# A change to a kernel

A Trainium2 kernel in raw Bass. Each change is traced through the code before it is run; then its result is given, and at the end why.

## The kernel

This version passes the check below. Parts that the changes do not touch are left out, as marked.

~~~python
from contextlib import ExitStack
import numpy as np
import concourse.bass as bass
from concourse import mybir
ALU = mybir.AluOpType
ACT = mybir.ActivationFunctionType
AXX = mybir.AxisListType.X
F32 = mybir.dt.float32
F16 = mybir.dt.float16
BF16 = mybir.dt.bfloat16
P = 128
C = 64
B = 32
HB = B // 2
SIDE = 16
HW = SIDE * SIDE
COLS = HB * HW
TW = 512
TILES = COLS // TW
PADW = SIDE + 1
# ... lines 21 to 27 left out
E = 16
HID = 128
SEG = [(0, 7), (7, 7), (14, 2)]
XSCALE = 2.0 ** 10
LAYOUT = {
    "conv0": dict(ident=128, dw0_w=9, dw0_s=1, dw0_b=1, f0_w1=256, f0_s1=1, f0_b1=1, f0_w2=64, f0_s2=1,
                  f0_b2=1),
    "attn": dict(wq=128, wk=128, wv=128, scale=128, pos=128, toep=16 * 128, dwc_b=1, proj=128, proj_b=1,
# ... lines 36 to 58 left out
def tile_of(ap, t):
    return ap[:, bass.ds(t * TW, TW)]
def padded(ap, t, dy, dx):
    off = (1 + dy) * PADW + 1 + dx
    v = ap[:, bass.ds(t * (2 * PADI) + off, 2 * PADI)]
    return v.rearrange("p (a r c) -> p a r c", a=2, r=PADW)[:, :, 0:SIDE, 0:SIDE]
def conv_ffn_stage(nc, m, layer, out, stats=None):
# ... lines 66 to 69 left out
    DVE_TAPS = range(1, 6)
    PE_TAPS = range(6, 9)
    with ExitStack() as c:
        def sb(name, shape, dt=F32):
            return c.enter_context(nc.sbuf_tensor(f"L{layer}_{name}", shape, dt))
        sem = c.enter_context(StageSemaphores(nc, f"L{layer}"))
        taps = sb("taps", [P, 9])
        diag = sb("diag", [P, len(PE_TAPS), P])
        acc = sb("acc", [P, 2, 2 * PADW * SIDE])
        hid = sb("hid", [P, 2, 2, TW])
        branch = sb("branch", [P, 2, TW])
        if layer == 0:
            xin = sb("xin", [P, COLS])
        taps_ready, diag_ready = sem("taps_ready"), sem("diag_ready")
        x_landed = [sem(f"x_landed{g}") for g in range(4)]
        pad_zeroed, pad_ready = sem("pad_zeroed"), sem("pad_ready")
        acc_ready, tap_step = sem("acc_ready"), sem("tap_step")
        conv_done, y_ready, up_done, hid_ready = sem("conv_done"), sem("y_ready"), sem("up_done"), sem("hid_ready")
        down_done, branch_ready, out_ready, stat_ready = (sem("down_done"), sem("branch_ready"),
                                                          sem("out_ready"), sem("stat_ready"))
# ... lines 90 to 95 left out
        def rows_of(t, q):
            off = (q // 3) * PADW + q % 3
            v = m.xpad[:, bass.ds(t * (2 * PADI) + off, 2 * PADI)].rearrange("p (r c) -> p r c", c=PADW)
            return v[:, 0:2 * SIDE + 1, 0:SIDE]
        def acc_rows(k):
            return acc[:, k, 0:(2 * SIDE + 1) * SIDE].rearrange("p (r c) -> p r c", c=SIDE)
        if layer == 0:
            @block.sync
            def _(sp):
                xd = m.x.rearrange("(h g b) c n -> g h c b n", h=2, b=4)
                for g in range(4):
                    if g == 0:
                        sp.dma_start(m.chunk["conv0"][:], m.dram["conv0"]).then_inc(m.conv0_landed, 16)
                    for h in range(2):
                        sp.dma_start(xin[C * h:C * h + C, g * 1024:(g + 1) * 1024].rearrange(
                            "p (b n) -> p b n", b=4), xd[g, h]).then_inc(x_landed[g], 16)
                for name, s in (("attn", m.attn_landed), ("rest", m.rest_landed)):
                    sp.dma_start(m.chunk[name][:], m.dram[name]).then_inc(s, 16)
                sp.dma_start(m.w12[:], m.dram["w12"]).then_inc(m.moe_landed, 16)
                sp.dma_start(m.w3[:], m.dram["w3"]).then_inc(m.moe_landed, 16)
        @block.gpsimd
        def _(pool):
            if layer == 0:
                pool.memset(m.xpad[:], 0.0).then_inc(pad_zeroed, 1)
                pool.wait_ge(pad_zeroed, 1)
                for g in range(4):
                    pool.wait_ge(x_landed[g], 32)
                    for a in range(2):
                        t = 2 * g + a
                        pool.tensor_copy(padded(m.xpad, t, 0, 0), images(xin[:, t * TW:(t + 1) * TW]))\
                            .then_inc(pad_ready, 1)
        @block.tensor
        def _(pe):
# ... lines 129 to 138 left out
            def up(i):
                for k in range(2):
                    t = 2 * i + k
                    pe.wait_ge(y_ready, t + 3)
                    for h in range(2):
                        pe.wait_ge(hid_ready, 2 * t + h + 1)
                        pe.matmul(m.bank[2 + 2 * k + h][:], w1[:, h * HID:(h + 1) * HID], tile_of(out, t),
                                  start=True, stop=True).then_inc(up_done, 1)
            def down(i):
                for k in range(2):
                    t = 2 * i + k
                    pe.wait_ge(branch_ready, t + 1)
                    for h in range(2):
                        pe.wait_ge(hid_ready, 2 * t + h + 5)
                        mm = pe.matmul(m.bank[6 + k][C * h:C * (h + 1), :], w2, hid[:, k, h, :],
                                       start=True, stop=True)
                    mm.then_inc(down_done, 1)
            pe.wait_ge(diag_ready, len(PE_TAPS))
            conv(0)
            with pe.Fori(0, PAIRS - 1) as i:
                up(i)
                conv(i + 1)
                down(i)
            up(PAIRS - 1)
            down(PAIRS - 1)
        @block.scalar
        def _(act):
            def first_tap(i):
                for k in range(2):
# ... lines 168 to 171 left out
                    act.activation(acc_rows(k), rows_of(t, 0), ACT.Identity, bias=dw_b[:, 0:1],
                                   scale=taps[:, 0:1]).then_inc(acc_ready, 1)
            def hidden(i):
                for k in range(2):
                    t = 2 * i + k
                    act.wait_ge(down_done, t + 1)
                    for h in range(2):
                        act.wait_ge(up_done, 2 * t + h + 1)
                        act.activation(hid[:, k, h, :], m.bank[2 + 2 * k + h][:], ACT.Relu, bias=b1[:, 0:1],
                                       scale=s1[:, 0:1]).then_inc(hid_ready, 1)
            def ffn_out(i):
                for k in range(2):
                    t = 2 * i + k
                    act.wait_ge(down_done, t + 3)
                    act.wait_ge(out_ready, t + 1)
                    act.activation(branch[:, k, :], m.bank[6 + k][:], ACT.Identity, bias=b2[:, 0:1],
                                   scale=s2[:, 0:1]).then_inc(branch_ready, 1)
            act.sem_inc(hid_ready, 4)
# ... lines 190 to 196 left out
            with act.Fori(0, PAIRS - 1) as i:
                first_tap(i + 1)
                hidden(i)
                ffn_out(i)
            hidden(PAIRS - 1)
            ffn_out(PAIRS - 1)
        @block.vector
        def _(dve):
            def conv(i):
                N = 2 * len(DVE_TAPS)
                for n, q in enumerate(DVE_TAPS):
                    for k in range(2):
                        t = 2 * i + k
                        if n == 0:
                            dve.wait_ge(acc_ready, t + 1)
                        else:
                            dve.wait_ge(tap_step, N * i + 2 * (n - 1) + k + 1)
                        dve.scalar_tensor_tensor(acc_rows(k), rows_of(t, q), taps[:, q:q + 1], acc_rows(k),
                                                 ALU.mult, ALU.add).then_inc(tap_step, 1)
                for k in range(2):
                    t = 2 * i + k
                    dve.wait_ge(conv_done, t + 1)
                    dve.wait_ge(tap_step, N * i + N - 1 + k)
                    a = acc[:, k, :].rearrange("p (a r c) -> p a r c", a=2, r=PADW)[:, :, 0:SIDE, :]
                    dve.tensor_tensor(images(tile_of(out, t)), images(m.bank[k][:]), a, ALU.add).then_inc(y_ready, 1)
            def finish(i):
                for k in range(2):
                    t = 2 * i + k
                    dve.wait_ge(branch_ready, t + 3)
                    y = tile_of(out, t)
                    dve.tensor_tensor(y, branch[:, k, :], y, ALU.add).then_inc(out_ready, 1)
                for k in range(2):
                    t = 2 * i + k
                    if stats is not None:
                        dve.wait_ge(out_ready, t + 3)
                        for a in range(2):
                            o = out[:, bass.ds(t * TW + a * HW, HW)]
                            dve.bn_stats(stats[:, bass.ds(t * 2 + a, 1), :], o).then_inc(stat_ready, 1)
            dve.sem_inc(y_ready, 2)
            dve.sem_inc(down_done, 2)
# ... lines 237 to 249 left out
            with dve.Fori(0, PAIRS - 1) as i:
# ... lines 251 to 259 left out
def attention_stage(nc, m, x2):
# ... lines 261 to 265 left out
    with ExitStack() as c:
        def sb(name, shape, dt=F32):
            return c.enter_context(nc.sbuf_tensor(f"att_{name}", shape, dt))
        sem = c.enter_context(StageSemaphores(nc, "att"))
# ... lines 270 to 291 left out
        s = {n: sem(n) for n in names}
        block = c.enter_context(nc.Block())
        bank = m.bank
# ... lines 295 to 298 left out
        def _(pool):
# ... lines 300 to 306 left out
            def windows(i):
                pool.wait_ge(s["qkv_done"], 6 * i + 1)
                for u in range(U):
                    k, w = u // NWIN, u % NWIN
                    pool.tensor_copy(region(xw[:, u, :], w // 3, w % 3, True),
                                     region(tile_of(x2, 2 * i + k), w // 3, w % 3, False))\
                        .then_inc(s["xw_ready"], 1)
            def add_up(i):
                for u in range(U):
# ... lines 316 to 320 left out
                    pool.tensor_tensor(padded(m.xpad, 2 * i + k, 0, 0)[:, :, r0:r0 + nr, c0:c0 + ncol],
                                       region(proj[:, u * P:(u + 1) * P], w // 3, w % 3, True),
                                       region(tile_of(x2, 2 * i + k), w // 3, w % 3, False), ALU.add)\
                        .then_inc(s["out_ready"], 1)
            windows(0)
            with pool.Fori(0, TILES // 2 - 1) as i:
# ... lines 327 to 330 left out
        def _(pe):
# ... lines 332 to 415 left out
            with pe.Fori(0, TILES // 2 - 1) as i:
# ... lines 417 to 419 left out
        def _(act):
# ... lines 421 to 425 left out
            act.activation(sc[:, 0, :], p["scale"], ACT.Abs).then_inc(s["act_ready0"], 1)
            act.wait_ge(s["act_ready0"], 1)
            act.activation(sc[:, 1, :], sc[:, 0, :], ACT.Exp, scale=-1.0).then_inc(s["act_ready0"], 1)
            act.wait_ge(s["act_ready0"], 2)
            act.activation(sc[:, 2, :], sc[:, 1, :], ACT.Ln, bias=1.0).then_inc(s["act_ready0"], 1)
            act.activation(sc[:, 3, :], p["scale"], ACT.Relu).then_inc(s["act_ready0"], 1)
# ... lines 432 to 468 left out
            def iteration(i, last):
                for g in range(6):
# ... lines 471 to 484 left out
                    elif g == 5:
# ... lines 486 to 508 left out
            with act.Fori(0, TILES // 2 - 1) as i:
# ... lines 510 to 512 left out
        def _(dve):
# ... lines 514 to 529 left out
            def over3(ap):
                return ap.unsqueeze(1).broadcast_to([P, 3, P])
            def grouped(ap):
                return ap.rearrange("p z (n c) -> p (z n) c", c=C)
# ... lines 534 to 549 left out
            def normalise(i, g):
# ... lines 551 to 560 left out
                dve.tensor_tensor(grouped(kq[:, g % 2]), grouped(cube[:]),
                                  factor[:, 1, :].unsqueeze(2).broadcast_to([P, 12, C]), ALU.mult)\
                   .then_inc(s["kq_ready"], 1)
            def mask_kv(i, n):
# ... lines 565 to 567 left out
                dve.tensor_tensor(kvm[:, n % 3, :, 0:P], b[:, 0:2 * P].rearrange("p (a n) -> p a n", a=2),
                                  p["headmask"].unsqueeze(1).broadcast_to([P, 2, P]), ALU.mult)
                dve.tensor_tensor(kvm[:, n % 3, :, P:YW],
                                  b[:, 2 * P:KVW].unsqueeze(2).broadcast_to([P, 2, 2 * NH]),
                                  p["headind"].unsqueeze(1).broadcast_to([P, 2, 2 * NH]), ALU.mult)\
                   .then_inc(s["kvm_ready"], 1)
            def divide(i, g):
# ... lines 575 to 582 left out
                dve.tensor_tensor(ysum[:, 3 * g:3 * g + 3, :].rearrange("p u (n d) -> p u n d", d=HD),
                                  ps[:, :, 0:P].rearrange("p u (n d) -> p u n d", d=HD),
                                  den[:, 1].unsqueeze(3).broadcast_to([P, 3, 2 * NH, HD]), ALU.mult)\
# ... lines 586 to 589 left out
            with dve.Fori(0, TILES // 2) as i:
# ... lines 591 to 614 left out
def weight_scale_stage(nc, m):
    p = m.par
    with ExitStack() as c:
        sem = c.enter_context(StageSemaphores(nc, "ws"))
        top = c.enter_context(nc.sbuf_tensor("ws_top", [P, 4], F32))
        ones = c.enter_context(nc.sbuf_tensor("ws_ones", [1, P], F32))
        step, turned, spread = sem("step"), sem("turned"), sem("spread")
# ... lines 622 to 629 left out
        def _(dve):
# ... lines 631 to 645 left out
            dve.tensor_scalar(m.unscale[:], m.wscale[:], 2.0 ** -12 / XSCALE, None, ALU.mult).then_inc(step, 1)
# ... lines 647 to 649 left out
def whiten_stage(nc, m):
    p = m.par
    with ExitStack() as c:
        def sb(name, shape, dt=F32):
            return c.enter_context(nc.sbuf_tensor(f"wh_{name}", shape, dt))
        sem = c.enter_context(StageSemaphores(nc, "wh"))
# ... lines 656 to 665 left out
        xc = sb("xc", [P, 2, TW])
        xt = sb("xt", [P, 2, TW])
        zero = sb("zero", [P, P])
        gram = sb("gram", [P, P])
        half = sb("half", [P, C])
# ... lines 671 to 674 left out
        rest = sb("rest", [P, 4, TW])
# ... lines 676 to 680 left out
        s = {n: sem(n) for n in names}
        block = c.enter_context(nc.Block())
        bank = m.bank
        @block.tensor
        def _(pe):
# ... lines 686 to 700 left out
            with pe.Fori(0, TILES // 2) as i:
# ... lines 702 to 729 left out
            with pe.Fori(0, TILES // 4) as i:
                for k in range(4):
# ... lines 732 to 734 left out
                    pe.matmul(bank[k + 1][:], wP[:], tile_of(m.xn, t), start=True, stop=True)\
                      .then_inc(s["app_done"], 1)
        @block.scalar
        def _(act):
# ... lines 739 to 748 left out
            with act.Fori(0, TILES // 2) as i:
# ... lines 750 to 754 left out
            with act.Fori(0, HB // 4) as i:
                for k in range(4):
                    n = 4 * i + k
                    act.activation(m.xn[:, bass.ds(n * HW, HW)], m.xa[:, bass.ds(n * HW, HW)], ACT.Identity,
                                   scale=a[:, bass.ds(n, 1)], bias=b[:, bass.ds(n, 1)]).then_inc(s["x_ready"], 1)
            act.wait_ge(s["gate_ready"], 1)
            with act.Fori(0, TILES // 4) as i:
                for k in range(4):
                    t = 4 * i + k
                    act.wait_ge(s["out_ready"], t + 1)
                    for q in range(2):
                        n = 2 * t + q
                        act.activation(rest[:, k, q * HW:(q + 1) * HW], m.xa[:, bass.ds(n * HW, HW)], ACT.Identity,
                                       scale=ga[:, bass.ds(n, 1)], bias=gb[:, bass.ds(n, 1)])\
                           .then_inc(s["rest_ready"], 1)
        @block.vector
        def _(dve):
# ... lines 772 to 806 left out
            def over16(v):
                return v.unsqueeze(2).broadcast_to([HB, 2, HD])
# ... lines 809 to 825 left out
            with dve.Fori(0, TILES // 2) as i:
                for k in range(2):
                    t = 2 * i + k
                    dve.wait_ge(s["xt_done"], t + 1)
                    for q in range(2):
                        n = 2 * t + q
                        dve.tensor_scalar(xc[:, k, q * HW:(q + 1) * HW], m.xa[:, bass.ds(n * HW, HW)],
                                          a[:, bass.ds(n, 1)], bc[:, bass.ds(n, 1)], ALU.mult, ALU.add)\
# ... lines 834 to 847 left out
            link(dve.tensor_tensor(half[:], pw[:, 3, 0:C], pw[:, 3, C:P], ALU.add))
            link(dve.tensor_tensor(sigma[:].rearrange("p (h n) -> p h n", h=2),
                                   half[:].unsqueeze(1).broadcast_to([P, 2, C]),
# ... lines 851 to 871 left out
            with dve.Fori(0, TILES // 4) as i:
                for k in range(4):
# ... lines 874 to 876 left out
                    dve.tensor_tensor(tile_of(m.xa, t), bank[k + 1][:], rest[:, k, :], ALU.add)\
                       .then_inc(s["out_ready"], 1)
def layer_norm_stage(nc, m, prefix, out_tile, scale=None):
    p = m.par
    R = 8
    with ExitStack() as c:
        sem = c.enter_context(StageSemaphores(nc, prefix))
        sq = c.enter_context(nc.sbuf_tensor(f"{prefix}_sq", [P, 4, TW], F32))
        std = c.enter_context(nc.sbuf_tensor(f"{prefix}_std", [P, 2, TW], F32))
        s = {n: sem(n) for n in ("warm", "zeroed", "centred", "sq_ready", "copied", "var_done", "std_ready",
                                 "unscaled", "inv_ready", "spread_done", "xn_ready")}
        block = c.enter_context(nc.Block())
        bank = m.bank
# ... lines 890 to 892 left out
        def _(pe):
            for i in range(GROUPS):
                for k in range(4):
# ... lines 896 to 899 left out
                    pe.matmul(bank[k][:], p["center"], tile_of(m.xa, t), start=True, stop=True)\
# ... lines 901 to 929 left out
        def _(dve):
            dve.memset(std[:], 0.0).then_inc(s["zeroed"], 1)
            for i in range(GROUPS):
# ... lines 933 to 939 left out
                if scale is not None:
                    inverse.then_inc(s["unscaled"], 1)
                    dve.wait_ge(s["unscaled"], i + 1)
                    inverse = dve.tensor_scalar(std[0:R, i, :], std[0:R, i, :], scale, None, ALU.mult)
# ... lines 944 to 949 left out
def slice_attention_stage(nc, m):
    p = m.par
    LOG_NEG_LOG_EPS = float(np.log(-np.log(np.float32(1e-6)), dtype=np.float32))
    with ExitStack() as c:
        def sb(name, shape, dt=F32):
            return c.enter_context(nc.sbuf_tensor(f"sl_{name}", shape, dt))
        b_slice = sb("b_slice", [P, 1])
        xps = sb("xps", [P, 2, TW])
        temp = sb("temp", [P, TW])
        inv, logit = sb("inv", [P, 2, TW]), sb("logit", [P, 2, TW])
        negmax = sb("negmax", [P, 2, 2])
        ex = sb("ex", [P, 2, 2, TW])
        tot, f = sb("tot", [P, 2, 4]), sb("f", [P, 4, 4])
        xpt = sb("xpt", [P, 2, 4, 2 * P])
        et = sb("et", [P, 2, TW])
# ... lines 965 to 969 left out
        sem = c.enter_context(StageSemaphores(nc, "sl"))
        s = {n: sem(n) for n in names}
        block = c.enter_context(nc.Block())
        bank = m.bank
        R = 2 * HEADS
        XP, XT, TM, LG, ET, GT, OB = bank[0], bank[1], bank[2], bank[3:5], bank[5], bank[6], bank[7]
        def run(engine, step):
# ... lines 977 to 979 left out
            with engine.Fori(0, TILES // 2 - 2) as i:
# ... lines 981 to 987 left out
        def _(pe):
            def step(t, k, ahead, first, second, third):
                u = t + 1
                def project(h):
                    pe.wait_ge(s["xps_ready"], 2 * (t + 2) + h + 1)
                    pe.matmul(XP[:], p["w_x"][:, h * P:(h + 1) * P], tile_of(m.xn, t + 2),
# ... lines 994 to 1038 left out
                if second:
# ... lines 1040 to 1043 left out
                    for h in range(2):
                        pe.wait_ge(s["et_ready"], 2 * t + h + 2)
                        for b in range(2):
                            for q in (2 * b, 2 * b + 1):
                                mm = pe.matmul(GT[:, (2 * h + b) * P:(2 * h + b + 1) * P],
# ... lines 1049 to 1104 left out
        def _(dve):
# ... lines 1106 to 1111 left out
            def step(t, k, ahead, first, second, third):
# ... lines 1113 to 1143 left out
                def normaliser(j):
# ... lines 1145 to 1150 left out
                    elif j == 1:
                        ins = dve.tensor_tensor(f[:, 1, :], tot[:, k, :], f[:, 0, :], ALU.mult)
                    elif j == 2:
                        ins = dve.tensor_scalar(f[:, 1, :], f[:, 1, :], 1e-5, None, ALU.add)
                    elif j == 3:
                        ins = dve.reciprocal(f[:, 2, :], f[:, 1, :])
                    elif j == 4:
# ... lines 1158 to 1164 left out
                if third:
                    dve.wait_ge(s["o_done"], t + 2)
                    xa = tile_of(m.xa, t - 1)
                    dve.scalar_tensor_tensor(xa, OB[:], p["b_out"][:, 0:1], xa, ALU.add, ALU.add)\
# ... lines 1169 to 1173 left out
                if second:
# ... lines 1175 to 1177 left out
                    dve.tensor_tensor(gtm[:], GT[:].rearrange("p (n g) -> p n g", n=4),
                                      p["headmask"].unsqueeze(1).broadcast_to([P, 4, P]), ALU.mult)\
# ... lines 1180 to 1195 left out
                if second:
# ... lines 1197 to 1199 left out
                    dve.tensor_tensor(bm[:], OB[:].rearrange("p (n g) -> p n g", n=4),
                                      f[:, 3, :].unsqueeze(2).broadcast_to([P, 4, P]), ALU.mult)\
# ... lines 1202 to 1208 left out
def lstm_stage(nc, m):
    p = m.par
    STEPS = 8
    CH = STEPS * HB
    SC = 2.0 ** 12
    with ExitStack() as c:
        def sb(name, shape, dt=F32):
            return c.enter_context(nc.sbuf_tensor(f"ls_{name}", shape, dt))
        xn = m.xn_steps
        hs = sb("hs", [P, 2 * STEPS, HB])
        hx, unscale = sb("hx", [P, 2, STEPS, HB]), sb("unscale", [P, STEPS, HB])
        wscaled = sb("wscaled", [P, 2 * E * HID])
# ... lines 1221 to 1231 left out
        sem = c.enter_context(StageSemaphores(nc, "ls"))
        s = {n: sem(n) for n in names}
        block = c.enter_context(nc.Block())
        bank = m.bank
        xa_bt = m.xa[:].rearrange("p (b t) -> p b t", b=HB)
        @block.tensor
        def _(pe):
# ... lines 1239 to 1241 left out
            def prepare(chunk, b, part):
                two = bank[b][:, 0:2 * CH].rearrange("p (s g b) -> p s g b", s=STEPS, g=2)
                sel = p["gate_sel"][0:3, :].rearrange("p (s g b) -> p s g b", s=STEPS, g=3)
                x = xn[:, bass.ds(chunk * CH, CH)]
                if part == 0:
                    pe.matmul(two, bias[0:3, :], sel[:, :, 0:2, :], start=True, stop=False, skip_group_check=True)
                elif part < 3:
                    pe.matmul(two[:, :, part - 1, :], u[:, part - 1, :], x, start=False, stop=False,
                              skip_group_check=True)
                elif part == 3:
# ... lines 1252 to 1257 left out
            for part in range(5):
                prepare(0, 0, part)
            with pe.Fori(0, HW // (2 * STEPS)) as i:
                for b in range(2):
                    for q in range(STEPS):
# ... lines 1263 to 1265 left out
                        for part in range(3):
                            for g in range(3):
                                pe.matmul(ig[:, g, :] if g < 2 else o, vp[part][:, g, :], h1[:],
                                          start=False, stop=False, skip_group_check=True)
                        pe.wait_ge(s["h2_ready"], t + 1)
                        for g in range(3):
                            for part in range(2):
                                mm = pe.matmul(ig[:, g, :] if g < 2 else o, vp[part][:, g, :], h2[:],
                                               start=False, stop=(part == 1), skip_group_check=True)
# ... lines 1275 to 1279 left out
        def _(act):
            act.activation(tc[:, 0:1], p["ident"][:, 0:1], ACT.Tanh).then_inc(s["warm"], 1)
            with act.Fori(0, HW // (2 * STEPS)) as i:
# ... lines 1283 to 1294 left out
        def _(pool):
# ... lines 1296 to 1299 left out
            pool.tensor_copy(m.wp[0][:], scaled).then_inc(s["split_step"], 1)
            pool.wait_ge(s["split_step"], 2)
            pool.tensor_tensor(m.wp[1][:], scaled, m.wp[0][:], ALU.subtract).then_inc(s["split_step"], 1)
            pool.memset(unscale[:], 1.0 / SC).then_inc(s["split_step"], 1)
            pool.wait_ge(s["split_step"], 4)
            with pool.Fori(0, HW // (2 * STEPS)) as i:
                for b in range(2):
                    j = 2 * i + b
                    pool.wait_ge(s["h32_ready"], STEPS * (j + 1))
                    pool.tensor_tensor(hx[:, b], hs[:, STEPS * b:STEPS * (b + 1), :], unscale[:], ALU.mult)\
                        .then_inc(s["scaled"], 1)
                    pool.wait_ge(s["scaled"], j + 3)
                    x = xa_bt[:, :, bass.ds(STEPS * j, STEPS)]
                    pool.tensor_tensor(x, hx[:, b].rearrange("p s b -> p b s"), x, ALU.add).then_inc(s["out_ready"], 1)
        @block.vector
        def _(dve):
# ... lines 1316 to 1339 left out
            with dve.Fori(0, HW // (2 * STEPS)) as i:
# ... lines 1341 to 1363 left out
def sigmoid_attention_stage(nc, m):
    p = m.par
    with ExitStack() as c:
        def sb(name, shape, dt=F32):
            return c.enter_context(nc.sbuf_tensor(f"sg_{name}", shape, dt))
        sem = c.enter_context(StageSemaphores(nc, "sg"))
        x = sb("x", [P, 2, TW])
        qz = sb("qz", [P, 2, 2, TW])
        xt = sb("xt", [P, 2, TW])
        att = sb("att", [P, 4, TW])
        names = "zeroed warm x_ready q_done q_ready xt_done xt_ready s_done att_ready v_done out_ready".split()
        s = {n: sem(n) for n in names}
        block = c.enter_context(nc.Block())
        bank = m.bank
        SB = (6, 7, 3, 2)
        def run(engine, step):
            step(-1, 1, True, False)
            with engine.Fori(0, TILES // 2 - 1) as i:
# ... lines 1382 to 1386 left out
        def _(pool):
            pool.sem_inc(s["v_done"], 8)
            with pool.Fori(0, TILES // 2) as i:
                for k in range(2):
                    t = 2 * i + k
                    pool.wait_ge(s["v_done"], 4 * t + 4)
                    pool.tensor_copy(x[:, k, :], tile_of(m.xn, t)).then_inc(s["x_ready"], 1)
        @block.tensor
        def _(pe):
            def step(t, k, prepare, attend):
# ... lines 1397 to 1405 left out
                def values(n):
                    h, b = n // 2, n % 2
                    pe.wait_ge(s["att_ready"], 4 * t + n + 5)
                    for q in range(2):
                        mm = pe.matmul(bank[k][C * h:C * (h + 1), b * HW:(b + 1) * HW],
                                       xt[:, k, (2 * b + q) * P + C * h:(2 * b + q) * P + C * (h + 1)],
# ... lines 1412 to 1436 left out
        def _(act):
# ... lines 1438 to 1442 left out
            def step(t, k, prepare, attend):
# ... lines 1444 to 1451 left out
                if prepare:
                    act.wait_ge(s["q_done"], u + 1)
                    act.wait_ge(s["v_done"], 4 * u + 4)
                    for h in range(2):
                        r = slice(C * h, C * (h + 1))
# ... lines 1457 to 1462 left out
        def _(dve):
# ... lines 1464 to 1466 left out
            def step(t, k, prepare, attend):
# ... lines 1468 to 1472 left out
                if attend:
                    dve.wait_ge(s["v_done"], 4 * t + 4 + 8)
                    xa = tile_of(m.xa, t)
                    dve.tensor_tensor(xa, bank[k][:], xa, ALU.add).then_inc(s["out_ready"], 1)
            run(dve, step)
def route_stage(nc, m):
    p = m.par
    G = TILES * 4 * 2
    with ExitStack() as c:
        def sb(name, shape, dt=F32):
            return c.enter_context(nc.sbuf_tensor(f"ro_{name}", shape, dt))
        sem = c.enter_context(StageSemaphores(nc, "ro"))
        x1 = sb("x1", [P, 2, TW], F16)
        lg = sb("lg", [P, G, E])
        e, e2, pick = sb("e", [P, G, E]), sb("e2", [P, G, E]), sb("pick", [P, G, E])
        masks = sb("masks", [P, 2, G, E])
        top = sb("top", [P, 4, G])
        dt = sb("dt", [2 * E, TILES, TW])
        names = "warm x1_ready first_part parts_ready gate_done lg_ready exp_in e_ready step d_ready dt_done "\
                "dt_ready stored"
        s = {n: sem(n) for n in names.split()}
        block = c.enter_context(nc.Block())
        bank = m.bank
        @block.tensor
        def _(pe):
            for t in range(TILES):
                if t >= 2:
                    pe.wait_ge(s["lg_ready"], t - 1)
                for q in range(4):
                    mm = pe.matmul(bank[4 + t % 2][:, q * 2 * E:(q + 1) * 2 * E],
                                   m.xn[:, t * TW + q * P:t * TW + (q + 1) * P], p["gate_w"], start=True, stop=True)
                mm.then_inc(s["gate_done"], 1)
            pe.wait_ge(s["d_ready"], 1)
            for t in range(TILES):
                if t >= 2:
                    pe.wait_ge(s["dt_ready"], t - 1)
                for q in range(4):
                    g = 2 * (4 * t + q)
                    mm = pe.transpose(bank[6 + t % 2][0:2 * E, q * P:(q + 1) * P],
                                      e2[:, g:g + 2, :].rearrange("p g e -> p (g e)"), p["ident"])
                mm.then_inc(s["dt_done"], 1)
        @block.scalar
        def _(act):
            act.activation(top[:, 3, 0:1], p["ident"][:, 0:1], ACT.Exp).then_inc(s["warm"], 1)
            act.wait_ge(s["warm"], 1)
            for t in range(TILES):
                if t >= 2:
                    act.wait_ge(s["parts_ready"], 2 * (t - 1))
                act.activation(x1[:, t % 2, :], tile_of(m.xn, t), ACT.Copy).then_inc(s["x1_ready"], 1)
                act.wait_ge(s["x1_ready"], t + 1)
                for h in range(2):
                    act.activation(m.xs[h][0:C, t * TW:(t + 1) * TW], x1[C * h:C * (h + 1), t % 2, :], ACT.Copy)\
                       .then_inc(s["first_part"], 1)
                if t == TILES // 2:
                    act.wait_ge(s["exp_in"], 1)
                    act.activation(e[:], lg[:], ACT.Exp).then_inc(s["e_ready"], 1)
            for t in range(TILES):
                act.wait_ge(s["dt_done"], t + 1)
                act.activation(dt[:, t, :], bank[6 + t % 2][0:2 * E, :], ACT.Copy).then_inc(s["dt_ready"], 1)
        @block.sync
        def _(sp):
            for t in range(TILES):
                sp.wait_ge(s["dt_ready"], t + 1)
                sp.dma_start(m.route[:, :, t, :].rearrange("h e n -> (h e) n"), dt[:, t, :])\
                  .then_inc(s["stored"], 16)
            sp.wait_ge(s["stored"], 16 * TILES)
        @block.gpsimd
        def _(pool):
            for t in range(TILES):
                pool.wait_ge(s["x1_ready"], t + 1)
                for h in range(2):
                    r = slice(C * h, C * (h + 1))
                    pool.tensor_tensor(m.xs[h][C:P, t * TW:(t + 1) * TW], m.xn[r, t * TW:(t + 1) * TW],
                                       x1[r, t % 2, :], ALU.subtract).then_inc(s["parts_ready"], 1)
        @block.vector
        def _(dve):
            for t in range(TILES):
                dve.wait_ge(s["gate_done"], t + 1)
                for q in range(4):
                    ins = dve.scalar_tensor_tensor(lg[:, 8 * t + 2 * q:8 * t + 2 * q + 2, :].rearrange(
                        "p h e -> p (h e)"), bank[4 + t % 2][:, q * 2 * E:(q + 1) * 2 * E], 1.0 / XSCALE,
                        p["gate_b"], ALU.mult, ALU.add)
                ins.then_inc(s["lg_ready"], 1)
            count = [0]
            def link(ins):
                count[0] += 1
                ins.then_inc(s["step"], 1)
                dve.wait_ge(s["step"], count[0])
            def over(v):
                return v.unsqueeze(2).broadcast_to([P, G, E])
            idx = p["idx_w"][:, 0:E].unsqueeze(1).broadcast_to([P, G, E])
            dve.wait_ge(s["lg_ready"], TILES)
            link(dve.tensor_reduce(top[:, 0, :], lg[:], AXX, ALU.max))
            dve.tensor_tensor(lg[:], lg[:], over(top[:, 0, :]), ALU.subtract).then_inc(s["exp_in"], 1)
            def first_of(mask):
                link(dve.tensor_reduce(top[:, 2, :], pick[:], AXX, ALU.max))
                link(dve.tensor_tensor(mask, pick[:], over(top[:, 2, :]), ALU.is_equal))
            dve.wait_ge(s["exp_in"], 1)
            link(dve.tensor_scalar(pick[:], lg[:], 0.0, None, ALU.is_equal))
            link(dve.tensor_tensor(pick[:], pick[:], idx, ALU.mult))
            first_of(masks[:, 0])
            dve.wait_ge(s["e_ready"], 1)
            link(dve.scalar_tensor_tensor(e2[:], masks[:, 0], -2.0, e[:], ALU.mult, ALU.add))
            link(dve.tensor_reduce(top[:, 1, :], e2[:], AXX, ALU.max))
            link(dve.tensor_tensor(pick[:], e2[:], over(top[:, 1, :]), ALU.is_equal))
            link(dve.tensor_tensor(pick[:], pick[:], idx, ALU.mult))
            first_of(masks[:, 1])
            link(dve.tensor_tensor(pick[:], masks[:, 0], masks[:, 1], ALU.add))
            link(dve.tensor_tensor(e2[:], pick[:], e[:], ALU.mult))
            link(dve.tensor_reduce(top[:, 3, :], e2[:], AXX, ALU.add))
            link(dve.reciprocal(top[:, 0, :], top[:, 3, :]))
# ... lines 1584 to 1713 stand in the diff
        at = 0
        for name, n in cols.items():
            views[name] = m.chunk[chunk][:, at:at + n]
            at += n
    return views
def build(nc, x, dram, out):
    m = Mem()
    m.x, m.dram, m.out = x, dram, out
    with ExitStack() as c:
        m.chunk = {n: c.enter_context(nc.sbuf_tensor(f"par_{n}", [P, widths(n)], F32)) for n in LAYOUT}
        m.w12 = c.enter_context(nc.sbuf_tensor("w12", [P, 2 * E * HID], F32))
# ... lines 1725 to 1731 stand in the diff
        m.moe_landed = c.enter_context(nc.semaphore("moe_landed"))
        m.par = param_views(m)
        m.eps5 = m.par["eps5"]
        conv_ffn_stage(nc, m, 0, m.xa)
        m.wrange = c.enter_context(nc.sbuf_tensor("wrange", [P, 2], F32))
        attention_stage(nc, m, m.xa)
        m.stats = c.enter_context(nc.sbuf_tensor("stats", [P, HB, 6], F32))
        m.wscale = c.enter_context(nc.sbuf_tensor("wscale", [P, 1], F32))
        m.unscale = c.enter_context(nc.sbuf_tensor("unscale", [P, 1], F32))
        conv_ffn_stage(nc, m, 1, m.xa, m.stats)
        weight_scale_stage(nc, m)
        m.xn = m.xpad[:, 0:COLS]
        whiten_stage(nc, m)
        def normed(t):
            return tile_of(m.xn, t).rearrange("p (b t) -> p b t", b=2)
        layer_norm_stage(nc, m, "ln2", normed)
        slice_attention_stage(nc, m)
        m.wp = [c.enter_context(nc.sbuf_tensor(f"wp{q}", [P, 2 * E * HID], F16)) for q in range(2)]
        CH = 8 * HB
        with nc.sbuf_tensor("xn_steps", [P, COLS + CH], F32) as xn_steps:
            m.xn_steps = xn_steps
            def normed_by_step(t):
                return xn_steps[:, 0:COLS].rearrange("p (t b) -> p b t", b=HB)[:, 2 * t:2 * t + 2, :]
            layer_norm_stage(nc, m, "ln3", normed_by_step)
            lstm_stage(nc, m)
        layer_norm_stage(nc, m, "ln4", normed)
        sigmoid_attention_stage(nc, m)
        m.route = nc.dram_tensor("route", (2, E, TILES, TW), F32, kind="Internal").ap()
        m.xs = [c.enter_context(nc.sbuf_tensor(f"xs{h}", [P, COLS], F16)) for h in range(2)]
        layer_norm_stage(nc, m, "ln5", normed, XSCALE)
        route_stage(nc, m)
        expert_stage(nc, m)
def both(w, cols=None):
    o = np.zeros((2 * w.shape[0], 2 * w.shape[1]), w.dtype)
    o[:w.shape[0], :w.shape[1]] = w
    o[w.shape[0]:, w.shape[1]:] = w
    return o
def twice(v):
    return np.concatenate([v, v], 0)
def rows(v):
    return np.ascontiguousarray(np.broadcast_to(v[None, :], (P, v.size)))
def by_half(w):
    o = np.zeros((P, 2 * w.shape[1]), w.dtype)
    o[:C, :w.shape[1]] = w
    o[C:, w.shape[1]:] = w
    return o
def out_by_half(w):
    o = np.zeros((w.shape[0], 2 * P), w.dtype)
    o[:, :C] = w
    o[:, P + C:] = w
    return o
def padded_rows(a, n=P):
    o = np.zeros((n, a.shape[1]), a.dtype)
    o[:a.shape[0]] = a
    return o
def lay_out(v):
    f = np.float32
    q = {}
    for n in (0, 1):
        q[f"dw{n}_w"] = twice(v[f"L0_conv_dw{n}_w"].reshape(C, 9))
        q[f"dw{n}_s"] = twice(v[f"L0_conv_dw{n}_s"][:, None])
        q[f"dw{n}_b"] = twice(v[f"L0_conv_dw{n}_b"][:, None])
        q[f"f{n}_w1"] = by_half(v[f"L0_conv_f{n}_w1"][:, :, 0, 0].T)
        q[f"f{n}_s1"] = v[f"L0_conv_f{n}_s1"][:, None]
        q[f"f{n}_b1"] = v[f"L0_conv_f{n}_b1"][:, None]
        q[f"f{n}_w2"] = v[f"L0_conv_f{n}_w2"][:, :, 0, 0].T
        q[f"f{n}_s2"] = twice(v[f"L0_conv_f{n}_s2"][:, None])
        q[f"f{n}_b2"] = twice(v[f"L0_conv_f{n}_b2"][:, None])
    q["wq"] = both(v["L0_conv_wq"].T)
    q["wk"] = both(v["L0_conv_wkv"][:C].T)
    q["wv"] = both(v["L0_conv_wkv"][C:].T)
    q["scale"] = rows(np.tile(v["L0_conv_scale_p"].reshape(C), 2))
    pos = np.zeros((P, P), f)
    for a in range(2):
        for h in range(2):
            pos[SLOT * a:SLOT * a + WR * WR, C * h:C * h + C] = v["L0_conv_pos"][0]
    q["pos"] = pos
    toep = np.zeros((P, HD, P), f)
    w = v["L0_conv_dwc_w"][:, 0]
    for ro in range(WR):
# ... lines 1812 to 1828 left out
    same = (i[:, None] // C == i[None, :] // C).astype(f)
    q["mean"] = same / f(C)
    q["center"] = np.eye(P, dtype=f) - same / f(C)
    half = (i[:, None] // C == np.arange(8)[None, :] % 2)
    tile = np.arange(8)[None, :] // 2
    q["var_rows"] = np.concatenate([(half & (tile == k)) / f(C) for k in range(4)], 1).astype(f)
    q["spread"] = np.concatenate([padded_rows((half & (tile == k)).T.astype(f)) for k in range(4)], 1)
    q["pair"] = (i[:, None] // 2 == i[None, :] // 2).astype(f) / f(2)
    q["fold"] = (i[:, None] % C == i[None, :] % C).astype(f)
# ... lines 1838 to 1866 left out
    q["idx_w"] = rows(np.tile(np.arange(E, 0, -1), 2).astype(f))
# ... lines 1868 to 1872 left out
    w12 = np.stack([v["L3_ffn_w1"], v["L3_ffn_w2"]], 1).transpose(2, 0, 1, 3).reshape(C, 2 * E * HID)
    arrays["w12"] = twice(w12)
    arrays["w3"] = v["L3_ffn_w3"].transpose(1, 0, 2).reshape(HID, E * C)
# ... lines 1876 to 1881 left out
def kernel(**inputs):
# ... lines 1883 to 1886 left out
    arrays = {"in_x": v["x"].reshape(B, C, HW)}
# ... lines 1888 to 1890 left out
    out = nc.dram_tensor("out", (B, C, HW), F32, kind="ExternalOutput").ap()
    build(nc, aps["in_x"], {n[3:]: a for n, a in aps.items() if n != "in_x"}, out)
    r = run_bass_kernel_spmd(nc, [arrays], core_ids=[0])
    return r.results[0]["out"].reshape(B, C, SIDE, SIDE)
~~~

## The check

Each version is built for the chip and then run in the instruction-level simulator with its race detector on. The run must end, and the outputs must be finite and agree with the reference within bounds. A version can fail by a data race, a semaphore race, a deadlock, NaN or inf, wrong values, a read of memory that it has not written, or a refusal by the build. The simulator fills memory that was never written with NaN and refuses most reads of bytes that still belong to an earlier tile.

## Change 1, to the kernel above

~~~diff
--- before.py
+++ after.py
@@ -1584,130 +1584,134 @@
             dve.tensor_tensor(e2[:], e2[:], over(top[:, 0, :]), ALU.mult).then_inc(s["d_ready"], 1)
 def expert_stage(nc, m):
     p = m.par
+    GS = 4
+    NG = TILES * E // GS
+    GT = E // GS
     with ExitStack() as c:
         def sb(name, shape, dt=F32):
             return c.enter_context(nc.sbuf_tensor(f"ex_{name}", shape, dt))
         sem = c.enter_context(StageSemaphores(nc, "ex"))
-        d = sb("d", [P, 2, E, TW])
-        gated, hid = sb("gated", [P, 2, TW]), sb("hid", [P, 2, TW])
-        part, acc = sb("part", [P, 2, TW]), sb("acc", [P, 2, TW])
+        d = sb("d", [P, GT, GS, TW])
+        gated, hid = sb("gated", [P, 2, 2 * TW]), sb("hid", [P, 2 * GS, 2 * TW])
+        part, acc = sb("part", [P, 2, 2, TW]), sb("acc", [P, 2, TW])
         s = {n: sem(n) for n in ("warm", "up1_done", "up2_done", "gated_ready", "hid_ready", "down_done",
                                  "part_ready", "acc_ready")}
-        EQ = 4
-        d_landed = [[sem(f"d_landed{k}_{q}") for q in range(E // EQ)] for k in range(2)]
+        d_landed = [sem(f"d_landed{q}") for q in range(GT)]
         stored = [sem(f"stored{k}") for k in range(2)]
         block = c.enter_context(nc.Block())
-        bank = m.bank
-        N = 2 * E
+        wide = m.wide
+        def pair_of_up(G, j):
+            return wide[(2 * G + j) % 4]
+        def pair_of_down(G, r):
+            return wide[(2 * G + r) % 4]
         @block.sync
         def _(sp):
             od = m.out.rearrange("(h g b) c n -> g h c b n", h=2, b=2)
-            sp.sem_inc(stored[0], 1)
-            sp.sem_inc(stored[1], 1)
-            def load_dispatch(t, k):
-                for q in range(E // EQ):
-                    for h in range(2):
-                        src = m.route[h:h + 1, q * EQ:(q + 1) * EQ, bass.ds(t, 1), :].rearrange(
-                            "h e t n -> (h t) e n")
-                        sp.dma_start(d[C * h:C * (h + 1), k, q * EQ:(q + 1) * EQ], src.broadcast_to([C, EQ, TW]))\
-                          .then_inc(d_landed[k][q], 16)
-            def store(t, k):
-                sp.wait_ge(s["acc_ready"], E * (t + 1) + 2)
+            def load_dispatch(G):
+                t, q = G // GT, G % GT
+                if t:
+                    sp.wait_ge(s["part_ready"], 2 * (G - GT) + 2)
                 for h in range(2):
-                    sp.dma_start(od[bass.ds(t, 1), h].rearrange("g c b n -> (g c) b n"),
-                                 acc[C * h:C * (h + 1), k, :].rearrange("p (b n) -> p b n", b=2))\
-                      .then_inc(stored[k], 16)
+                    src = m.route[h:h + 1, q * GS:(q + 1) * GS, t:t + 1, :].rearrange("h e t n -> (h t) e n")
+                    sp.dma_start(d[C * h:C * (h + 1), q], src.broadcast_to([C, GS, TW])).then_inc(d_landed[q], 16)
+            def store(t):
+                sp.wait_ge(s["acc_ready"], E * (t + 1))
+                for h in range(2):
+                    sp.dma_start(od[t:t + 1, h].rearrange("g c b n -> (g c) b n"),
+                                 acc[C * h:C * (h + 1), t % 2, :].rearrange("p (b n) -> p b n", b=2))\
+                      .then_inc(stored[t % 2], 16)
+            for G in range(NG):
+                load_dispatch(G)
+                if G >= 2 * GT - 1 and G % GT == GT - 1:
+                    store(G // GT - 1)
+            store(TILES - 1)
             for k in range(2):
-                load_dispatch(k, k)
-            with sp.Fori(0, TILES // 2 - 1) as i:
-                for k in range(2):
-                    store(2 * i + k, k)
-                    load_dispatch(2 * i + k + 2, k)
-            for k in range(2):
-                store(TILES - 2 + k, k)
-            for k in range(2):
-                sp.wait_ge(stored[k], 32 * (TILES // 2) + 1)
+                sp.wait_ge(stored[k], 32 * (TILES // 2))
         @block.gpsimd
         def _(pool):
-            pool.sem_inc(s["acc_ready"], 2)
-            with pool.Fori(0, TILES // 2) as i:
-                for k in range(2):
-                    t = 2 * i + k
-                    pool.wait_ge(stored[k], 32 * i + 1)
-                    for e in range(E):
-                        pool.wait_ge(s["part_ready"], E * t + e + 3)
-                        if e:
-                            pool.wait_ge(s["acc_ready"], E * t + e + 2)
-                        pool.tensor_tensor(acc[:, k, :], part[:, e % 2, :],
-                                           acc[:, k, :] if e else tile_of(m.xa, t), ALU.add)\
-                            .then_inc(s["acc_ready"], 1)
+            for t in range(TILES):
+                if t >= 2:
+                    pool.wait_ge(stored[t % 2], 32 * (t // 2))
+                for e in range(E):
+                    pool.wait_ge(s["part_ready"], (t * E + e) // 2 + 1)
+                    if e:
+                        pool.wait_ge(s["acc_ready"], E * t + e)
+                    pool.tensor_tensor(acc[:, t % 2, :], part[:, (e // 2) % 2, e % 2, :],
+                                       acc[:, t % 2, :] if e else tile_of(m.xa, t), ALU.add)\
+                        .then_inc(s["acc_ready"], 1)
         @block.tensor
         def _(pe):
-            pe.sem_inc(s["down_done"], 1)
-            def up(t, n):
-                e, h = n // 2, n % 2
-                x = m.xs[h][:, bass.ds(t * TW, TW)]
-                for w in range(2):
-                    pe.wait_ge(s["gated_ready"] if w == 0 else s["hid_ready"], N * t + n + 1)
+            def up(G, j):
+                n, w = G * GS + j // 2, j % 2
+                t, e = n // E, n % E
+                if j < 2:
+                    if G:
+                        pe.wait_ge(s["hid_ready"] if w else s["gated_ready"], n)
+                elif j < 4:
+                    if G >= 2:
+                        pe.wait_ge(s["part_ready"], 2 * (G - 2) + (j - 2) + 1)
+                else:
+                    pe.wait_ge(s["hid_ready"] if w else s["gated_ready"], n - 1)
+                for h in range(2):
                     for q in range(2):
-                        mm = pe.matmul(bank[2 * w + n % 2][:], m.wp[q][:, (2 * e + w) * HID:(2 * e + w + 1) * HID],
-                                       x, start=(q == 0), stop=(q == 1))
-                    mm.then_inc(s["up1_done"] if w == 0 else s["up2_done"], 1)
-            def down(t, n):
-                e, h = n // 2, n % 2
-                pe.wait_ge(s["hid_ready"], N * t + n + 3)
-                if h == 0:
-                    pe.wait_ge(s["part_ready"], E * t + e + 1)
-                mm = pe.matmul(bank[4 + e % 2][C * h:C * (h + 1), :], m.w3[:, e * C:(e + 1) * C],
-                               hid[:, n % 2, :], start=True, stop=True)
+                        mm = pe.matmul(pair_of_up(G, j)[:, h * TW:(h + 1) * TW],
+                                       m.wp[q][:, (2 * e + w) * HID:(2 * e + w + 1) * HID],
+                                       m.xs[h][:, t * TW:(t + 1) * TW], start=(q == 0), stop=(q == 1))
+                mm.then_inc(s["up2_done"] if w else s["up1_done"], 1)
+            def down(G, r):
+                pe.wait_ge(s["gated_ready"], GS * (G + 1))
+                pe.wait_ge(s["hid_ready"], GS * (G + 1))
+                for n in range(G * GS + 2 * r, G * GS + 2 * r + 2):
+                    for h in range(2):
+                        mm = pe.matmul(pair_of_down(G, r)[C * h:C * (h + 1), n % 2 * TW:(n % 2 + 1) * TW],
+                                       m.w3[:, n % E * C:(n % E + 1) * C],
+                                       hid[:, n % (2 * GS), h * TW:(h + 1) * TW], start=True, stop=True)
                 mm.then_inc(s["down_done"], 1)
-            with pe.Fori(0, TILES // 2) as i:
-                for r in range(2 * N + 2):
-                    if r < 2 * N:
-                        up(2 * i + r // N, r % N)
-                    if r >= 2:
-                        down(2 * i + (r - 2) // N, (r - 2) % N)
+            for G in range(NG + 1):
+                if G < NG:
+                    for j in range(2 * GS):
+                        up(G, j)
+                if G:
+                    for r in range(2):
+                        down(G - 1, r)
         @block.scalar
         def _(act):
-            act.sem_inc(s["gated_ready"], 2)
             act.activation(gated[:, 0, 0:1], p["ident"][:, 0:1], ACT.Silu).then_inc(s["warm"], 1)
             act.wait_ge(s["warm"], 1)
-            with act.Fori(0, TILES // 2) as i:
-                for k in range(2):
-                    for n in range(N):
-                        r = N * (2 * i + k) + n
-                        act.wait_ge(s["up1_done"], r + 1)
-                        act.wait_ge(s["hid_ready"], r + 1)
-                        act.activation(gated[:, n % 2, :], bank[n % 2][:], ACT.Silu, scale=m.unscale[:, 0:1])\
-                           .then_inc(s["gated_ready"], 1)
+            for n in range(TILES * E):
+                act.wait_ge(s["up1_done"], n + 1)
+                if n >= 2:
+                    act.wait_ge(s["hid_ready"], n - 1)
+                act.activation(gated[:, n % 2, :], pair_of_up(n // GS, 2 * (n % GS))[:], ACT.Silu,
+                               scale=m.unscale[:, 0:1]).then_inc(s["gated_ready"], 1)
         @block.vector
         def _(dve):
-            dve.sem_inc(s["hid_ready"], 2)
-            dve.sem_inc(s["part_ready"], 2)
-            with dve.Fori(0, TILES // 2) as i:
-                for k in range(2):
-                    t = 2 * i + k
-                    def hidden(n):
-                        r = N * t + n
-                        dve.wait_ge(s["up2_done"], r + 1)
-                        dve.wait_ge(s["gated_ready"], r + 3)
-                        dve.wait_ge(s["down_done"], N * t + max(n - 1, 0) + 1)
-                        dve.tensor_tensor(hid[:, n % 2, :], bank[2 + n % 2][:], gated[:, n % 2, :], ALU.mult)\
-                           .then_inc(s["hid_ready"], 1)
-                    def gather(e):
-                        dve.wait_ge(s["down_done"], N * t + 2 * e + 3)
-                        dve.wait_ge(s["acc_ready"], E * t + e + 1)
-                        if e % EQ == 0:
-                            dve.wait_ge(d_landed[k][e // EQ], 32 * (i + 1))
-                        dve.scalar_tensor_tensor(part[:, e % 2, :], bank[4 + e % 2][:], m.unscale[:, 0:1], d[:, k, e, :],
-                                                 ALU.mult, ALU.mult)\
-                           .then_inc(s["part_ready"], 1)
-                    for e in range(E):
-                        hidden(2 * e)
-                        hidden(2 * e + 1)
-                        if e:
-                            gather(e - 1)
-                    gather(E - 1)
+            def hidden(n):
+                dve.wait_ge(s["up2_done"], n + 1)
+                dve.wait_ge(s["gated_ready"], n + 1)
+                if n >= 2 * GS:
+                    dve.wait_ge(s["down_done"], 2 * (n // GS - 1))
+                dve.tensor_tensor(hid[:, n % (2 * GS), :], pair_of_up(n // GS, 2 * (n % GS) + 1)[:], gated[:, n % 2, :],
+                                  ALU.mult).then_inc(s["hid_ready"], 1)
+            def weigh(G, r):
+                t = G // GT
+                dve.wait_ge(s["down_done"], 2 * G + r + 1)
+                if 2 * G + r >= 2:
+                    dve.wait_ge(s["acc_ready"], 2 * (2 * G + r - 1))
+                if r == 0:
+                    dve.wait_ge(d_landed[G % GT], 32 * (t + 1))
+                dve.scalar_tensor_tensor(part[:, r], pair_of_down(G, r)[:].rearrange("p (e n) -> p e n", e=2),
+                                         m.unscale[:, 0:1], d[:, G % GT, 2 * r:2 * r + 2, :], ALU.mult, ALU.mult)\
+                   .then_inc(s["part_ready"], 1)
+            for G in range(NG + 1):
+                if G >= 2:
+                    for r in range(2):
+                        weigh(G - 2, r)
+                if G < NG:
+                    for k in range(GS):
+                        hidden(G * GS + k)
+            for r in range(2):
+                weigh(NG - 1, r)
 def param_views(m):
     views = {}
     for chunk, cols in LAYOUT.items():
@@ -1725,7 +1729,8 @@
         m.w3 = c.enter_context(nc.sbuf_tensor("w3", [P, E * C], F32))
         m.xpad = c.enter_context(nc.sbuf_tensor("xpad", [P, (HB + 1) * PADI + 2 * PADW + 2], F32))
         m.xa = c.enter_context(nc.sbuf_tensor("xa", [P, COLS], F32))
-        m.bank = [c.enter_context(nc.psum_tensor(f"bank{k}", [P, TW], F32)) for k in range(8)]
+        m.wide = [c.enter_context(nc.psum_tensor(f"wide{k}", [P, 2 * TW], F32)) for k in range(4)]
+        m.bank = [m.wide[k // 2][:, k % 2 * TW:(k % 2 + 1) * TW] for k in range(8)]
         m.conv0_landed = c.enter_context(nc.semaphore("conv0_landed"))
         m.attn_landed = c.enter_context(nc.semaphore("attn_landed"))
         m.rest_landed = c.enter_context(nc.semaphore("rest_landed"))
~~~

### Trace

1. The diff, hunk by hunk.
 - `GS, NG, GT` are 4, 32 and 4, from `TILES` = 8 and `E` = 16.
 - `d` becomes [P,4,4,512], `gated` [P,2,1024], `hid` [P,8,1024], `part` [P,2,2,512]. `d_landed` becomes four semaphores.
 - `pair_of_up` and `pair_of_down` index the four two-bank tensors `wide`.
 - sync: loops are unrolled; loads wait on `part_ready`, stores on `acc_ready`.
 - gpsimd: unrolled; `part` is indexed by `(e // 2) % 2, e % 2`.
 - tensor: `up(G, j)` and `down(G, r)`, with `down(G - 1, r)` issued after all eight ups of G.
 - scalar and vector: one instruction per expert over 1024 columns; `weigh` handles two experts.
 - `build`: `m.wide` is four [P,1024] PSUM tensors, and `m.bank` is slices of them.

2. Allocation and operands. Each `wide` takes 4 KiB per partition, so four fill the 16 KiB of PSUM. `m.bank[k]` is a 512-column half, aligned to one bank, so earlier stages keep one bank per name. Each matmul in `up` writes `h * TW:(h + 1) * TW`, one bank. `down` writes `n % 2 * TW`, one bank, on 64 partitions chosen by h. The two `start=True` writes there touch different quadrants. ACT and DVE read 1024 columns across two banks; the Trainium skill's advanced-details page says one instruction may read several PSUM banks. In SBUF the stage goes from 80 KiB to 84 KiB; the full total cannot be formed because the parameter widths are partly left out, and the growth is small.

3. Dispatch loads. For G=4, t=1, q=0, the load waits `part_ready` ≥ 2·0+2 = 2, meaning both `weigh(0, r)` have read `d[:, 0]`. `weigh(4, 0)` then waits `d_landed[0]` ≥ 64. The second pair of DMAs on that semaphore is issued only after the first 32 was consumed, so no partial count can be mistaken. For the last, G=31 waits `part_ready` ≥ 56, which is `weigh(27, 1)`. These are ordered.

4. Stores and accumulation. `store(0)` follows the load of G=7 and waits `acc_ready` ≥ 16. Pool at t=2 waits `stored[0]` ≥ 32. `weigh` at index 2G+r=2 rewrites `part[:, 0]` and waits `acc_ready` ≥ 2, the two adds that read it. At index 63 it waits 124, the adds of index 61. Adds of one tile are chained by `pool.wait_ge(s["acc_ready"], E * t + e)`. This ring closes.

5. `hid` and `gated` slots. `hidden(8)` reuses slot 0 and waits `down_done` ≥ 2·(2−1) = 2, which is `down(0, 0)` and `down(0, 1)`, the readers of experts 0 to 3. `gated` slot n%2 is rewritten after `hid_ready` ≥ n−1, the read of n−2. Both hold.

6. PSUM reuse among ups, G=0. j=0..3 write wide0..3; j=4 is n=2 on wide0 and waits `gated_ready` ≥ 1, the Silu of n=0. j=7 is n=3 on wide3 and waits `hid_ready` ≥ 2, the product of n=1. For G=1, j=0 writes wide2, last holding `up(0, 6)` with n=3, and waits `gated_ready` ≥ 4. j=2 and j=3 write wide0 and wide1, last holding n=2, covered by the waits of j=0 and j=1. Ups against ups are ordered so far.

7. Where does `down(0, 0)` land, and what is in that pair? `pair_of_down(0, 0)` is `wide[0]`. It is issued after the ups of G=1. `pair_of_up(1, 6)` is `wide[(2 + 6) % 4]`, also `wide[0]`, holding the first projection of n=7. ACT reads it in the Silu of n=7, which raises `gated_ready` to 8. Likewise `down(0, 1)` goes to wide1, where `up(1, 7)` put the second projection of n=7, read by `hidden(7)`, which raises `hid_ready` to 8.

8. Does a wait in `down` cover that? Its lines are `pe.wait_ge(s["gated_ready"], GS * (G + 1))` and the same for `hid_ready`, with G=0 inside the call: both are 4. Values 8 would be needed. The last ups issued before it waited 6 on `gated_ready` (j=6, n−1) and 6 on `hid_ready` (j=7). So PE knows only that experts up to n=5 are consumed. Silu of n=7 itself waits `up1_done` ≥ 8 and `hid_ready` ≥ 6, neither of which depends on `down(0, 0)`. Nothing orders the ACT read of wide0 with the PE write into wide0. The same holds for the DVE read of wide1 and `down(0, 1)`. The PE also gets there early: after `up(1, 7)` its next waits are already met, so it overwrites columns 0 to 511 while Silu is starting. The PSUM page of the Trainium skill warns that a TensorE write and another engine's access in one bank and quadrant at once is a collision, not something the hardware arbitrates.

9. A middle trip, G=16. `down(15, r)` uses `wide[(30 + r) % 4]` = wide2, wide3; `up(16, 6)` and `up(16, 7)` use `wide[(32 + 6) % 4]` = wide2 and wide3. The waits are 64 while the reads of n=67 raise the counts to 68. It recurs each group. At G=32 there are no ups, so the final `down(31, r)` escapes: wide2 and wide3 last held by ups with n=126, covered by 128.

10. The other side: who protects a down result until `weigh` reads it? `up(2, 0)` writes wide0, which holds `down(0, 0)`. It waits only `gated_ready` ≥ 8. `weigh(0, 0)` runs on DVE after `hidden(7)`, and raises `part_ready` to 1. That wait stands in the `j < 4` branch, on `up(2, 2)`, which writes wide2. So `up(2, 0)` can overwrite wide0 before or during `weigh(0, 0)`, a second unordered pair. `up(2, 1)` against `weigh(0, 1)` on wide1 is alike.

11. Could a stall come first? `up(2, 2)` needs `weigh(0, 0)`, which needs `down(0, 0)`, already issued ahead of it. `hidden(8)` needs `down_done` 2, also ahead. ACT n=7 needs `hid_ready` 6, which has no dependence on `down`. No cycle appears.

12. Weighing. The first fault met is the pair of `down(0, 0)` and the Silu of n=7 on wide0, unordered on every schedule; the `up(2, 0)` overwrite of `down(0, 0)` follows. The overwritten sums would also make values wrong, but the race detector should speak first, during the second group of the expert stage. The forecast is a data race in PSUM.

Verdict before the run: it fails with a data race (chance of passing: 4 in 100).

### Result

The version failed with a data race.

~~~text
PsumBankConflict: PSUM bank conflict (core 0): Activation READ(wide0) and the earlier PE WRITE(wide0) both use PSUM bank 0, partitions 0-31, and nothing orders them: the earlier instruction is PE instruction #5605 and engine Activation is only synchronized with PE instructions through #5600.
Prior Instruction I-7864 :  PE Matmult wait:S[ex_hid_ready]>=4 out=[dt.float32@wide0_set:[[1024, 64], [1, 512]]] in=[dt.float32@ex_hid_set:[[8192, 128], [1, 512]], dt.float32@w3_set:[[1024, 128], [1, 64]]] start_tensor_calc=True stop_tensor_calc=True tile_size=(128, 64) tile_position=(0, 0) 
Current Instruction I-9471 : ACT Activation wait:S[ex_hid_ready]>=6 out=[dt.float32@ex_gated_set+1024:[[2048, 128], [1, 1024]]] in=[dt.float32@wide0_set:[[1024, 128], [1, 1024]], 0, dt.float32@unscale_set:[[1, 128], [1, 1]], 0] func=ActivationFunctionType.Silu  update:S[ex_gated_ready]++1
~~~

## Trying a fix

Steps 7, 8 and 10 found it: PE write I-7864 is `down(0, 0)` on `wide0`, and the Activation read I-9471 the Silu of n=7. `pair_of_down` lacks a two-pair offset to match the `part_ready` waits; `down` must wait for expert `GS * (G + 2) - 2`.

~~~diff
--- before.py
+++ after.py
@@ -1604,5 +1604,5 @@
             return wide[(2 * G + j) % 4]
         def pair_of_down(G, r):
-            return wide[(2 * G + r) % 4]
+            return wide[(2 * G + 2 + r) % 4]
         @block.sync
         def _(sp):
@@ -1660,6 +1660,6 @@
                 mm.then_inc(s["up2_done"] if w else s["up1_done"], 1)
             def down(G, r):
-                pe.wait_ge(s["gated_ready"], GS * (G + 1))
-                pe.wait_ge(s["hid_ready"], GS * (G + 1))
+                pe.wait_ge(s["gated_ready"], min(GS * (G + 2) - 1, TILES * E))
+                pe.wait_ge(s["hid_ready"], min(GS * (G + 2) - 1, TILES * E))
                 for n in range(G * GS + 2 * r, G * GS + 2 * r + 2):
                     for h in range(2):
~~~

`down(0, r)` now takes wide2 and wide3, last read for n=6, covered by counts of 7. `up(2, 2)` and `up(2, 3)` reuse them behind `part_ready` 1 and 2. The new risk is deadlock: `hidden(10)`, needed by `down(1, 0)`, needs only `down_done` 2. The last call is capped at 128, which also covers n=127 on wide0 and wide1. A fault in stores or loads could have been hidden, but their counts close. Chance of passing: 92 in 100.

The patched version passed the check.

The run confirms that the patched version ends with right values and no race in the simulator; it was not run on a chip. The offset and the waits were not tested apart. The forecast's "needs only `down_done` 2" is too narrow: `hidden(10)` also waits for `up2_done` 11 and `gated_ready` 11, and follows `weigh(0, r)`. None of these needs `down(1, 0)`, so no cycle forms. The patch cures the fault, but for G below 31 `down(G, 0)` now also waits for the product of expert `GS * (G + 2) - 2`, where its pair needs only that expert's Silu.

## Why change 1 failed

The deciding rule, stated by the message and by the PSUM page of the Trainium skill, is that two engines on one bank and quadrant must be ordered. That page says the hardware does not arbitrate, so a run on a chip could end with an error and wrong data (not run).

The old kernel kept down results in `bank[4 + e % 2]`, apart from banks 0 to 3 of the ups, and `down` waited for `part_ready` before it rewrote them.

The trace in hindsight. The forecast was right. Step 8 decided it: 4 waited for, 6 known to PE, 8 needed. The result settles the wide0 pair of step 7. The wide1 pair, `down(0, 1)` against `hidden(7)`, is not named by the message but follows from the same counts. Step 10's second fault is real by the code, but was not run by itself. The patched version lacks it: the results of `down(0, r)` lie in wide2 and wide3, which `up(2, 2)` and `up(2, 3)` rewrite only after `part_ready` 1 and 2.

To carry over. Where two kinds of matmul result rotate through the same PSUM tensors, find for each write the last tenant in PE issue order, and compare the highest count that PE has waited for by then with the count that tenant's reader raises. Then check that the wait guarding the new tenant stands on the write that replaces it, or ahead of that write in PE order.
